# A change to a kernel

A Trainium2 kernel in Tile. Each change is traced through the code before it is run; then its result is given, and at the end why.

## The inputs

The reference program's inputs, by name, type and shape:

~~~text
L0_attn_hidden_states: float32 [8, 256, 256]
L0_attn_Wq: float32 [2048, 256]
L0_attn_Wk: float32 [2048, 256]
L0_attn_Wv: float32 [2048, 256]
L0_attn_Wg: float32 [2048, 256]
L0_attn_Wo: float32 [256, 2048]
L0_attn_Ws1: float32 [16, 256]
L0_attn_Ws2: float32 [1024, 16]
L0_attn_bs2: float32 [1024]
L0_attn_g_norm_weight: float32 [128]
L0_ffn_gate_W_packed: int32 [2048, 128]
L0_ffn_gate_scales: float32 [2048, 8]
L0_ffn_up_W_packed: int32 [2048, 128]
L0_ffn_up_scales: float32 [2048, 8]
L0_ffn_down_W_packed: int32 [256, 1024]
L0_ffn_down_scales: float32 [256, 64]
~~~

## The kernel

This version passes the check below. Lines that stand in the diff are not repeated here, as marked.

~~~python
from contextlib import ExitStack
import numpy as np
import concourse.bass as bass
import concourse.tile as tile
from concourse import mybir
from concourse._compat import with_exitstack
from concourse.masks import make_identity, make_upper_triangular
F32 = mybir.dt.float32
I32 = mybir.dt.int32
AF = mybir.ActivationFunctionType
ALU = mybir.AluOpType
AX = mybir.AxisListType
PSUM = bass.MemoryType.PSUM
P = 128
B, T, D = 8, 256, 256
H, DK, M = 16, 128, 64
MLP = 2048
NQ = MLP // 32 // 8
NTOK = B * T
G = 512
NG = NTOK // G
TC = G // P
EPS = 1e-5
CLAMP = 32.0
# ... lines 25 to 30 stand in the diff
    const = ctx.enter_context(tc.tile_pool(name="const", bufs=1))
# ... lines 32 to 42 stand in the diff
    mask = const.tile([P, 3 * P], F32, tag="mask", name="mask")
    tri, ones = mask[:, 0:P], mask[:, P : 2 * P]
    nhalf = const.tile([P, TC], F32, tag="nhalf", name="nhalf")
    bm2 = const.tile([P, 1], F32, tag="bm2", name="bm2")
    bm6 = const.tile([P, 1], F32, tag="bm6", name="bm6")
    cos = const.tile([P, T], F32, tag="cos", name="cos")
    sin = const.tile([P, T], F32, tag="sin", name="sin")
    w_s1 = const.tile([P, 2, 64], F32, tag="w_s1", name="w_s1")
    w_s2 = const.tile([64, H * M], F32, tag="w_s2", name="w_s2")
    one_at = const.tile([64, 1], F32, tag="one_at", name="one_at")
    gw = const.tile([P, 1], F32, tag="gw", name="gw")
    w_o = const.tile([P, H, D], F32, tag="w_o", name="w_o")
    w_gate = const.tile([P, 2, MLP], F32, tag="w_gate", name="w_gate")
    w_up = const.tile([P, 2, MLP], F32, tag="w_up", name="w_up")
# ... lines 57 to 62 stand in the diff
            out=res[:, g * TC : (g + 1) * TC, :],
# ... lines 64 to 72 stand in the diff
    for r in (0, 32):
# ... lines 74 to 83 stand in the diff
    make_upper_triangular(nc, mask[:, 2 * P : 3 * P])
    nc.gpsimd.memset(nhalf, -0.5)
# ... lines 86 to 91 stand in the diff
        rstd = ln.tile([P, TC], F32, tag="rstd", name="rstd")
        for i in range(TC):
            nc.vector.bn_stats(st[:, i, :], res[:, g * TC + i, :])
# ... lines 95 to 100 stand in the diff
                nc.vector.tensor_scalar(
                    xn[:, i, :], res[:, g * TC + h + i, :], mv[:, h + i, 0:1],
                    rstd[:, h + i : h + i + 1], ALU.subtract, ALU.mult,
                )
            yield
            ps = bank()
            for c in range(2):
                for i in range(2):
                    nc.tensor.transpose(
                        ps[:, (2 * c + i) * P : (2 * c + i + 1) * P], xn[:, i, c::2], ident
# ... lines 111 to 194 stand in the diff
                for i in (0, 2):
                    ffn_down(g, q, i)
# ... lines 197 to 202 stand in the diff
        for h in range(0, H, 4):
            nc.sync.dma_start(out=w_o[:, h : h + 4, :], in_=a["wo"][:, h : h + 4, :])
            nc.gpsimd.tensor_scalar(
                w_o[:, h : h + 4, :], w_o[:, h : h + 4, :], gw, 0.5, ALU.mult, ALU.mult
            )
    def low_rank(g):
        rT = p1.tile([64, G], F32, tag="rT", name="rT")
        ps = bank()
        for c in range(2):
            nc.tensor.matmul(
                ps[0:64, :], lhsT=w_s1[:, c, :], rhs=xT[:, c, g * G : (g + 1) * G],
                start=c == 0, stop=c == 1,
# ... lines 215 to 241 stand in the diff
            nc.tensor.matmul(ps[:, ts], lhsT=rT[0:17, ts], rhs=w_s2[0:17, ms], start=True, stop=True)
# ... lines 243 to 311 stand in the diff
                )
                nc.tensor.matmul(
                    ok[:, 2 * b + 1, mj], lhsT=at[:, P : 2 * P], rhs=es[:, 2 * b, mj],
                    start=True, stop=False,
                )
                nc.tensor.matmul(
# ... lines 318 to 486 stand in the diff
        np.arange(0, DK, 2, dtype=np.float32) / np.float32(DK)
    )
    ang = (pos[None, :] * inv[:, None].astype(np.float32)).astype(np.float32)
    c, s = np.cos(ang).astype(np.float32), np.sin(ang).astype(np.float32)
    return np.concatenate([c, c]), np.concatenate([-s, s])
def _layout(x):
    c = np.ascontiguousarray
    half = MLP // 2
    def pairs(ws):
        w = np.stack([w.T.reshape(P, 2, H // 2, 2 * DK) for w in ws])
        return c(w.transpose(3, 1, 0, 2, 4))
    def packed_in(w):
        return c(w.reshape(half, 2, -1).transpose(2, 1, 0).reshape(-1, MLP))
    cos, sin = _tables()
    n = {k: np.asarray(v) for k, v in x.items()}
    at, ff = "L0_attn_", "L0_ffn_"
    return {
        "x": c(n[at + "hidden_states"].reshape(NTOK, D)),
        "wqkvg": pairs([n[at + w] for w in ("Wq", "Wk", "Wv", "Wg")]),
        "wo": c(n[at + "Wo"].T.reshape(H, DK, D).transpose(1, 0, 2)),
        "ws1": c(np.pad(n[at + "Ws1"].T.reshape(P, 2, 1, 16), [(0, 0)] * 3 + [(0, 16)]).repeat(2, 2).reshape(P, 128)),
        "one_at": (np.arange(64) % 32 == 16).astype(np.float32).reshape(64, 1),
        "ws2": c(n[at + "Ws2"].T),
        "bs2": c(n[at + "bs2"].reshape(1, H * M)),
        "gw": c(n[at + "g_norm_weight"].reshape(DK, 1)),
        "gate": packed_in(n[ff + "gate_W_packed"]),
        "gate_s": packed_in(n[ff + "gate_scales"]),
        "up": packed_in(n[ff + "up_W_packed"]),
        "up_s": packed_in(n[ff + "up_scales"]),
        "down": c(n[ff + "down_W_packed"].T.reshape(8, P, D).transpose(1, 0, 2).reshape(P, MLP)),
        "down_s": c(n[ff + "down_scales"].T.reshape(8, NQ, D).transpose(1, 0, 2).reshape(NQ, MLP)),
        "cos": c(cos),
        "sin": c(sin),
    }
def kernel(**inputs):
    import concourse.bacc as bacc
    from concourse.bass_utils import run_bass_kernel_spmd
    nc = bacc.Bacc("TRN2", target_bir_lowering=False, num_devices=1)
    arrays, aps = {}, {}
    for name, v in _layout(inputs).items():
        key = f"in_{name}_dram"
        arrays[key] = v
        aps[name] = nc.dram_tensor(key, v.shape, mybir.dt.from_np(v.dtype), kind="ExternalInput").ap()
    out = nc.dram_tensor("out_0_dram", (NTOK, D), F32, kind="ExternalOutput").ap()
    with tile.TileContext(nc) as tc:
        layer_kernel(tc, aps, out)
    r = run_bass_kernel_spmd(nc, [arrays], core_ids=[0])
    return r.results[0]["out_0_dram"].reshape(B, T, D)
~~~

## The check

Each version is built for the chip and then run in the instruction-level simulator with its race detector on. The run must end, and the outputs must be finite and agree with the reference within bounds. A version can fail by a data race, a semaphore race, a deadlock, NaN or inf, wrong values, a read of memory that it has not written, or a refusal by the build. The simulator fills memory that was never written with NaN and refuses most reads of bytes that still belong to an earlier tile. Tile gives a tile its slot at its first write; tiles of one tag take their slots in the order in which the code first writes them, while other ready work may be reordered; a deadlock over slots is found when the kernel is built. The race detector takes semaphore waits and drains, with what follows from them, as order. Queue order serves between TensorE's matmuls and transposes, except in the row-tile case below; on another engine it does not order a compute instruction's write after an earlier compute instruction's read, whatever the distance. It also counts as data races, when nothing orders them, two engines on one PSUM bank and 32-partition quadrant, reads included; two matmuls from different row tiles of one tiling mode into one bank and quadrant; and two Pool instructions in which different Q7 cores both read or both write the same 16 partitions, the cores being counted from each operand's start partition. A wait on an engine's compute instruction covers its earlier compute instructions. Most reads of SBUF or PSUM bytes last written under another tensor's name are refused, padding included.

## Change 1, to the kernel above

~~~diff
--- before.py
+++ after.py
@@ -25,6 +25,23 @@
 SCALE = DK ** -0.5
 GELU_C = 0.7978845608028654
 GELU_A = 0.044715
+POS = {
+    "scores": (0.0, 0.04),
+    "turn": 0.07,
+    "softmax": 0.15,
+    "weights": (0.19, 0.22),
+    "low": 0.2,
+    "states": 0.3,
+    "outputs": (0.3, 0.36),
+    "back": (0.55, 0.6),
+    "close": (0.1, 0.25),
+    "rope": (0.4, 0.5, 0.6, 0.7),
+    "sums": 0.55,
+    "vg": (0.12, 0.33, 0.45, 0.65),
+}
+NORMS = {1: 1, 3: 2, 5: 3}
+LAST = [1.8, 2.0]
+DUE = [3, 6, 6, 7, 8, 9, 10, 11, 12, 12, 13, 14, 15, 16, 17, 18, 18, 19, 20, 21, 22, 23, 24]
 @with_exitstack
 def layer_kernel(ctx: ExitStack, tc: tile.TileContext, a: dict, out: bass.AP):
     nc = tc.nc
@@ -32,11 +49,35 @@
     ps_p = ctx.enter_context(tc.tile_pool(name="ps", bufs=8, space=PSUM))
     ln = ctx.enter_context(tc.tile_pool(name="ln", bufs=1))
     ff = ctx.enter_context(tc.tile_pool(name="ff", bufs=2))
-    aw = ctx.enter_context(tc.tile_pool(name="aw", bufs=2))
+    de = ctx.enter_context(tc.tile_pool(name="de", bufs=1))
+    aw = ctx.enter_context(tc.tile_pool(name="aw", bufs=1))
     p1 = ctx.enter_context(tc.tile_pool(name="p1", bufs=1))
     p2 = ctx.enter_context(tc.tile_pool(name="p2", bufs=2))
+    chains = []
+    held = {}
+    def need(*gens):
+        while any(c in chains for c in gens):
+            tick()
+    def tick():
+        for c in list(chains):
+            if next(c, chains) is chains:
+                chains.remove(c)
+    def new(pool, shape, tag, bufs=1, dtype=F32):
+        users = held.setdefault(tag, [])
+        if len(users) >= bufs:
+            need(*users[-bufs])
+        t = pool.tile(shape, dtype, tag=tag, name=tag, bufs=bufs)
+        users.append([])
+        at_tag[id(t)] = t, users[-1]
+        return t
+    at_tag = {}
+    def chain(gen, *tiles):
+        chains.append(gen)
+        for t in tiles:
+            at_tag[id(t)][1].append(gen)
+        return gen
     def bank():
-        return ps_p.tile([P, 512], F32, tag="ps", name="ps")
+        return new(ps_p, [P, 512], "ps", 8)
     res = const.tile([P, NTOK // P, D], F32, tag="res", name="res")
     xT = const.tile([P, 2, NTOK], F32, tag="xT", name="xT")
     ident = const.tile([P, P], F32, tag="ident", name="ident")
@@ -57,6 +98,7 @@
     w_down = const.tile([P, 2, MLP], F32, tag="w_down", name="w_down")
     w_dn = w_down.rearrange("p n (c d) -> p (n c) d", d=D)
     steps = [(g, hp) for g in range(NG) for hp in range(H // 2)]
+    N = len(steps)
     wts = {}
     def load_x(g):
         nc.sync.dma_start(
@@ -64,9 +106,10 @@
             in_=a["x"][g * G : (g + 1) * G, :].rearrange("(i p) d -> p i d", p=P),
         )
     def load_w(n, k):
-        w = aw.tile([P, 2, 2, 2 * DK], F32, tag=f"wts{k}", name=f"wts{k}")
-        nc.sync.dma_start(out=w, in_=a["wqkvg"][steps[n][1]][:, k : k + 2])
-        wts[n, k] = w
+        if n < N:
+            w = aw.tile([P, 2, 2, 2 * DK], F32, tag=f"wts{k}", name=f"wts{k}")
+            nc.sync.dma_start(out=w, in_=a["wqkvg"][steps[n][1]][:, k : k + 2])
+            wts[n, k] = w
     load_x(0)
     nc.sync.dma_start(out=w_s1.rearrange("p c f -> p (c f)"), in_=a["ws1"])
     nc.sync.dma_start(out=one_at, in_=a["one_at"])
@@ -74,10 +117,9 @@
         nc.sync.dma_start(out=w_s2[r : r + 16, :], in_=a["ws2"])
         nc.sync.dma_start(out=w_s2[r + 16 : r + 17, :], in_=a["bs2"])
     load_w(0, 0)
-    load_w(0, 2)
     nc.sync.dma_start(out=cos, in_=a["cos"])
     nc.sync.dma_start(out=sin, in_=a["sin"])
-    load_w(1, 0)
+    load_w(0, 2)
     make_identity(nc, ident)
     nc.gpsimd.memset(ones, 1.0)
     make_upper_triangular(nc, mask[:, 0:P])
@@ -86,6 +128,7 @@
     nc.gpsimd.memset(bm2, -2.0)
     nc.gpsimd.memset(bm6, -6.0)
     ctx.enter_context(tc.manual_schedule())
+    normed = {}
     def norm(g):
         st = ln.tile([P, TC, 6], F32, tag="st", name="st")
         mv = ln.tile([P, TC, 2], F32, tag="mv", name="mv")
@@ -95,6 +138,7 @@
             nc.vector.bn_aggr(mv[:, i, :], st[:, i, :])
         nc.vector.tensor_scalar(rstd, mv[:, :, 1], EPS, None, ALU.add)
         nc.gpsimd.tensor_tensor(rstd, rstd, nhalf, ALU.pow)
+        yield
         for h in (0, 2):
             xn = ln.tile([P, 2, D], F32, tag="xn", name="xn")
             for i in range(2):
@@ -111,84 +155,115 @@
                     )
             t = g * G + h * P
             nc.scalar.copy(xT[:, :, t : t + 2 * P], ps.rearrange("p (c t) -> p c t", c=2))
+            yield
     LD, CH = 512, 256
-    def decode():
-        for name, w in (("gate", w_gate), ("up", w_up), ("down", w_down)):
-            for l in range(0, MLP, LD):
-                pks = ff.tile([P, LD], I32, tag="f", name="pk", bufs=8)
-                scs = ff.tile([P, LD], F32, tag="f", name="sc", bufs=8)
-                nc.sync.dma_start(out=pks, in_=a[name][:, l : l + LD])
-                for r in range(8):
-                    nc.sync.dma_start(
-                        out=scs[16 * r : 16 * r + 16, :],
-                        in_=a[name + "_s"][r : r + 1, l : l + LD].to_broadcast([16, LD]),
-                    )
-                for o in range(0, LD, CH):
-                    part(pks[:, o : o + CH], scs[:, o : o + CH], w[:, :, l + o : l + o + CH])
-                    yield
-    def part(pk, sc, w):
-        u = ff.tile([P, 2, CH], I32, tag="f", name="u", bufs=8)
-        sg = ff.tile([P, 2, CH], I32, tag="f", name="sg", bufs=8)
-        nc.vector.tensor_scalar(u[:, 0, :], pk, 7, None, ALU.bitwise_and)
-        nc.vector.tensor_scalar(u[:, 1, :], pk, 4, 7, ALU.logical_shift_right, ALU.bitwise_and)
-        nc.vector.tensor_scalar(sg[:, 0, :], pk, 8, 28, ALU.bitwise_and, ALU.logical_shift_left)
-        nc.vector.tensor_scalar(sg[:, 1, :], pk, 128, 24, ALU.bitwise_and, ALU.logical_shift_left)
-        ra = ff.tile([P, 2, CH], F32, tag="f", name="ra", bufs=8)
-        rb = ff.tile([P, 2, CH], F32, tag="f", name="rb", bufs=8)
-        nc.scalar.activation(ra, u, AF.Relu, bias=bm2, scale=0.5)
-        nc.scalar.activation(rb, u, AF.Relu, bias=bm6)
-        nc.gpsimd.tensor_tensor(ra, ra, rb, ALU.add)
-        nc.vector.scalar_tensor_tensor(rb, u, 0.5, ra, ALU.mult, ALU.add)
-        nc.gpsimd.tensor_tensor(rb, rb, sc.unsqueeze(1).to_broadcast([P, 2, CH]), ALU.mult)
-        nc.vector.tensor_tensor(w.bitcast(I32), rb.bitcast(I32), sg, ALU.bitwise_xor)
+    packed = {}
+    parts = {}
+    def load_packed(m):
+        if m < 12:
+            q, name = m // 3, ("gate", "up", "down")[m % 3]
+            pk = new(de, [P, LD], "pk", 2, I32)
+            sc = new(de, [P, LD], "sc", 2)
+            nc.sync.dma_start(out=pk, in_=a[name][:, q * LD : (q + 1) * LD])
+            for r in range(8):
+                nc.sync.dma_start(
+                    out=sc[16 * r : 16 * r + 16, :],
+                    in_=a[name + "_s"][r : r + 1, q * LD : (q + 1) * LD].to_broadcast([16, LD]),
+                )
+            packed[m] = pk, sc
+    def decode(m, o):
+        if o == 0:
+            load_packed(m + 1)
+        q, w = m // 3, (w_gate, w_up, w_down)[m % 3]
+        pks, scs = packed[m]
+        pk, sc = pks[:, o : o + CH], scs[:, o : o + CH]
+        w = w[:, :, q * LD + o : q * LD + o + CH]
+        u, sg = (new(de, [P, 2, CH], k, 1, I32) for k in ("u", "sg"))
+        ra, rb = (new(de, [P, 2, CH], k, 1) for k in ("ra", "rb"))
+        def work():
+            nc.vector.tensor_scalar(u[:, 0, :], pk, 7, None, ALU.bitwise_and)
+            nc.vector.tensor_scalar(u[:, 1, :], pk, 4, 7, ALU.logical_shift_right, ALU.bitwise_and)
+            yield
+            nc.scalar.activation(ra, u, AF.Relu, bias=bm2, scale=0.5)
+            nc.scalar.activation(rb, u, AF.Relu, bias=bm6)
+            yield
+            nc.vector.tensor_scalar(sg[:, 0, :], pk, 8, 28, ALU.bitwise_and, ALU.logical_shift_left)
+            nc.vector.tensor_scalar(sg[:, 1, :], pk, 128, 24, ALU.bitwise_and, ALU.logical_shift_left)
+            nc.gpsimd.tensor_tensor(ra, ra, rb, ALU.add)
+            yield
+            nc.vector.scalar_tensor_tensor(rb, u, 0.5, ra, ALU.mult, ALU.add)
+            yield
+            nc.gpsimd.tensor_tensor(rb, rb, sc.unsqueeze(1).to_broadcast([P, 2, CH]), ALU.mult)
+            yield
+            yield
+            nc.vector.tensor_tensor(w.bitcast(I32), rb.bitcast(I32), sg, ALU.bitwise_xor)
+        parts[q, m, o] = chain(work(), pks, scs, u, sg, ra, rb)
     inter = {}
-    left = [MLP // P // 4 + H // 2 // 2] * NG
-    def added(g, i):
-        done[g, i] = done.get((g, i), 0) + 1
-        if done[g, i] == left[g]:
-            t = g * TC + i
+    done = {}
+    left = 4 + H // 2 // 2
+    def added(t):
+        done[t] = done.get(t, 0) + 1
+        if done[t] == left:
             nc.sync.dma_start(
                 out=out[t * P : (t + 2) * P, :].rearrange("(i p) d -> p i d", p=P),
                 in_=res[:, t : t + 2, :],
             )
-    done = {}
+    def add_to(t, ps):
+        r = res[:, t : t + 2, :]
+        nc.vector.tensor_tensor(r, ps, r, ALU.add)
+        added(t)
+        yield
     def ffn_block(g, n):
         gs = slice(g * G, (g + 1) * G)
         ns = slice(n * P, (n + 1) * P)
-        pg = bank()
+        if g == 0 and n % 4 == 0:
+            need(*(c for (q, _, _), c in parts.items() if q == n // 4))
+        pg = pgt = bank()
         for c in range(2):
             nc.tensor.matmul(
                 pg, lhsT=w_gate[:, c, ns], rhs=xT[:, c, gs], start=c == 0, stop=c == 1
             )
-        t = ff.tile([P, G], F32, tag="f", name="t", bufs=8)
-        nc.scalar.activation(t, pg, AF.Square)
-        nc.gpsimd.tensor_scalar(t, t, GELU_A, 1.0, ALU.mult, ALU.add)
-        nc.vector.tensor_tensor(t, pg, t, ALU.mult)
+        t = new(ff, [P, G], "t", 2)
+        def gated():
+            nc.scalar.activation(t, pg, AF.Square)
+            yield
+            nc.gpsimd.tensor_scalar(t, t, GELU_A, 1.0, ALU.mult, ALU.add)
+            yield
+            nc.vector.tensor_tensor(t, pg, t, ALU.mult)
+            yield
+            nc.scalar.activation(t, t, AF.Tanh, scale=GELU_C)
+            yield
+            nc.vector.scalar_tensor_tensor(t, t, 1.0, pg, ALU.add, ALU.mult)
+        first = chain(gated(), pgt, t)
         yield
         pu = bank()
         for c in range(2):
             nc.tensor.matmul(
                 pu, lhsT=w_up[:, c, ns], rhs=xT[:, c, gs], start=c == 0, stop=c == 1
             )
-        nc.scalar.activation(t, t, AF.Tanh, scale=GELU_C)
-        nc.vector.scalar_tensor_tensor(t, t, 1.0, pg, ALU.add, ALU.mult)
-        it = ff.tile([P, G], F32, tag="f", name="inter", bufs=8)
-        nc.vector.scalar_tensor_tensor(it, t, 0.5, pu, ALU.mult, ALU.mult)
-        inter[g, n] = it
+        it = new(ff, [P, G], "inter", 5)
+        def both():
+            while first in chains:
+                yield
+            nc.vector.scalar_tensor_tensor(it, t, 0.5, pu, ALU.mult, ALU.mult)
+            yield
+        inter[g, n] = it, chain(both(), t, it, pu)
     def ffn_down(g, q, i):
-        ps = bank().rearrange("p (i d) -> p i d", i=2)
+        need(*(inter[g, n][1] for n in range(4 * q, 4 * q + 4)))
+        pst = bank()
+        ps = pst.rearrange("p (i d) -> p i d", i=2)
         for k in range(2):
             for n in range(4 * q, 4 * q + 4):
                 nc.tensor.matmul(
-                    ps[:, k, :], lhsT=inter[g, n][:, (i + k) * P : (i + k + 1) * P],
+                    ps[:, k, :], lhsT=inter[g, n][0][:, (i + k) * P : (i + k + 1) * P],
                     rhs=w_dn[:, n, :], start=n % 4 == 0, stop=n % 4 == 3,
                 )
-        r = res[:, g * TC + i : g * TC + i + 2, :]
-        nc.vector.tensor_tensor(r, ps, r, ALU.add)
-        added(g, i)
+        chain(add_to(g * TC + i, ps), pst)
     def ffn():
-        for g in range(NG):
-            for q in range(4):
+        for q in range(4):
+            for g in range(NG):
+                for _ in normed.pop(g, ()):
+                    pass
                 for n in range(4 * q, 4 * q + 4):
                     yield from ffn_block(g, n)
                     yield
@@ -197,6 +272,7 @@
                     yield
     cos_b = cos.unsqueeze(1).to_broadcast([P, 2, T])
     sin_b = sin.unsqueeze(1).to_broadcast([P, 2, T])
+    of = {n: {} for n in range(N)}
     rTs = {}
     def load_wo():
         nc.sync.dma_start(out=gw, in_=a["gw"])
@@ -215,27 +291,12 @@
             )
         nc.scalar.activation(rT, ps[0:64, :], AF.Identity, bias=one_at)
         rTs[g] = rT
-    def rope(w, gs, tag):
-        ps = bank()
-        for c in range(2):
-            nc.tensor.matmul(ps, lhsT=w[:, c, :], rhs=xT[:, c, gs], start=c == 0, stop=c == 1)
-        y = p2.tile([P, 2, T], F32, tag=tag, name=tag)
-        z = p2.tile([P, 2, T], F32, tag="z", name="z")
-        pv = ps.rearrange("p (b t) -> p b t", b=2)
-        nc.scalar.copy(z[0:64], pv[64:128])
-        nc.scalar.copy(z[64:128], pv[0:64])
-        nc.vector.tensor_tensor(y, pv, cos_b, ALU.mult)
-        nc.gpsimd.tensor_tensor(z, z, sin_b, ALU.mult)
-        nc.gpsimd.tensor_tensor(y, y, z, ALU.add)
-        return y
-    def project_qk(n):
+    def states(n):
         g, hp = steps[n]
-        gs = slice(g * G, (g + 1) * G)
         ms = slice(hp * P, (hp + 1) * P)
-        w, rT, to = wts[n, 0], rTs[g], of[n]
-        es = to["es"] = p2.tile([P, TC, P], F32, tag="es", name="es")
-        esT = to["esT"] = p2.tile([P, G], F32, tag="esT", name="esT", bufs=3)
-        enz = to["enz"] = p2.tile([P, TC, P], F32, tag="enz", name="enz")
+        rT, to = rTs[g], of[n]
+        es = to["es"] = new(p1, [P, TC, P], "es")
+        esT = to["esT"] = new(p2, [P, G], "esT", 2)
         ps, psT = bank(), bank()
         for i in range(TC):
             ts = slice(i * P, (i + 1) * P)
@@ -243,69 +304,108 @@
             nc.tensor.matmul(
                 psT[:, ts], lhsT=w_s2[32:49, ms], rhs=rT[32:49, ts], start=True, stop=True
             )
-        for t, q in ((es.rearrange("p i m -> p (i m)"), ps), (esT, psT)):
-            nc.vector.tensor_scalar(t, q, CLAMP, -CLAMP, ALU.min, ALU.max)
-            nc.scalar.activation(t, t, AF.Exp)
+        def work():
+            both = ((es.rearrange("p i m -> p (i m)"), ps), (esT, psT))
+            for t, q in both:
+                nc.vector.tensor_scalar(t, q, CLAMP, -CLAMP, ALU.min, ALU.max)
+            yield
+            for t, q in both:
+                nc.scalar.activation(t, t, AF.Exp)
+        to["states"] = chain(work(), ps, psT, es, esT)
+    def sums(n):
+        to = of[n]
+        need(to["states"])
+        es = to["es"]
+        enz = to["enz"] = new(p1, [P, TC, P], "enz")
+        pst = bank()
+        ps = pst.rearrange("p (i m) -> p i m", m=P)
+        nc.tensor.matmul(ps[:, 0::2, :], lhsT=tri, rhs=es[:, 0::2, :], start=True, stop=True)
+        nc.tensor.matmul(ps[:, 1::2, :], lhsT=ones, rhs=es[:, 0::2, :], start=True, stop=False)
+        nc.tensor.matmul(ps[:, 1::2, :], lhsT=tri, rhs=es[:, 1::2, :], start=False, stop=True)
+        def work():
+            for i in range(TC):
+                nc.vector.reciprocal(enz[:, i, :], ps[:, i, :])
+                yield
+        to["sums"] = chain(work(), pst, enz)
+    def rope(n, j, which):
+        g, hp = steps[n]
+        w = wts[n, 0][:, which, :, j * DK : (j + 1) * DK]
+        ps = bank()
+        for c in range(2):
+            nc.tensor.matmul(
+                ps, lhsT=w[:, c, :], rhs=xT[:, c, g * G : (g + 1) * G], start=c == 0, stop=c == 1
+            )
+        tag = "qk"[which]
+        y = new(p2, [P, 2, T], tag, 2)
+        z = new(p2, [P, 2, T], "z", 2)
+        pv = ps.rearrange("p (b t) -> p b t", b=2)
+        def work():
+            nc.scalar.copy(z[0:64], pv[64:128])
+            nc.scalar.copy(z[64:128], pv[0:64])
+            nc.vector.tensor_tensor(y, pv, cos_b, ALU.mult)
+            yield
+            nc.gpsimd.tensor_tensor(z, z, sin_b, ALU.mult)
+            nc.gpsimd.tensor_tensor(y, y, z, ALU.add)
+        of[n][tag, j] = y, chain(work(), ps, y, z)
+    def value(n, i):
+        to = of[n]
+        if i == 0:
+            to["v"] = new(p2, [P, TC, 2 * DK], "v", 2)
+        v, (pst, ps) = to["v"], vg(n, 0, i)
+        def work():
+            nc.scalar.copy(v[:, i : i + 2, :], ps)
+            yield
+        to["v", i] = chain(work(), pst, v)
+    def gate(n, i):
+        to = of[n]
+        if i == 0:
+            to["sg"] = new(p2, [P, TC, 2 * DK], "sgate", 2)
+        s, (pst, ps) = to["sg"][:, i : i + 2, :], vg(n, 1, i)
+        def work():
+            nc.scalar.activation(s, ps, AF.Tanh, scale=0.5)
+            yield
+            nc.vector.scalar_tensor_tensor(s, s, 1.0, ps, ALU.add, ALU.mult)
+        to["sg", i] = chain(work(), pst, to["sg"])
+    def vg(n, which, i):
+        g, w = steps[n][0], wts[n, 2]
+        pst = bank()
+        ps = pst.rearrange("p (i d) -> p i d", i=2)
+        for k in range(2):
+            tt = slice(g * G + (i + k) * P, g * G + (i + k + 1) * P)
+            for c in range(2):
+                nc.tensor.matmul(
+                    ps[:, k, :], lhsT=xT[:, c, tt], rhs=w[:, which, c, :],
+                    start=c == 0, stop=c == 1,
+                )
+        return pst, ps
+    def masked(ts, pss):
+        for t, ps in zip(ts, pss):
+            nc.vector.tensor_tensor(t, ps[:, 0 : 3 * P], mask, ALU.mult)
         yield
-        to["q"], to["k"] = [], []
-        for j in range(2):
-            js = slice(j * DK, (j + 1) * DK)
-            to["q"].append(rope(w[:, 0, :, js], gs, "q"))
-            yield
-            to["k"].append(rope(w[:, 1, :, js], gs, "k"))
-            yield
-            if j == 0:
-                ps = bank().rearrange("p (i m) -> p i m", m=P)
-                nc.tensor.matmul(ps[:, 0::2, :], lhsT=tri, rhs=es[:, 0::2, :], start=True, stop=True)
-                nc.tensor.matmul(ps[:, 1::2, :], lhsT=ones, rhs=es[:, 0::2, :], start=True, stop=False)
-                nc.tensor.matmul(ps[:, 1::2, :], lhsT=tri, rhs=es[:, 1::2, :], start=False, stop=True)
-                for i in range(TC):
-                    nc.vector.reciprocal(enz[:, i, :], ps[:, i, :])
-                yield
-    def project_vg(n):
-        g, hp = steps[n]
-        w, to = wts[n, 2], of[n]
-        v = to["v"] = p2.tile([P, TC, 2 * DK], F32, tag="v", name="v")
-        sg = to["sg"] = p2.tile([P, TC, 2 * DK], F32, tag="sgate", name="sgate")
-        for which in (0, 1):
-            for i in range(0, TC, 2):
-                ps = bank().rearrange("p (i d) -> p i d", i=2)
-                for k in range(2):
-                    tt = slice(g * G + (i + k) * P, g * G + (i + k + 1) * P)
-                    for c in range(2):
-                        nc.tensor.matmul(
-                            ps[:, k, :], lhsT=xT[:, c, tt], rhs=w[:, which, c, :],
-                            start=c == 0, stop=c == 1,
-                        )
-                if which == 0:
-                    nc.scalar.copy(v[:, i : i + 2, :], ps)
-                else:
-                    s = sg[:, i : i + 2, :]
-                    nc.scalar.activation(s, ps, AF.Tanh, scale=0.5)
-                    nc.vector.scalar_tensor_tensor(s, s, 1.0, ps, ALU.add, ALU.mult)
-                yield
-    def scores(n):
-        q, k = of[n]["q"], of[n]["k"]
-        ats = of[n]["at"] = {}
+    def scores(n, j):
+        (q, qc), (k, kc) = of[n]["q", j], of[n]["k", j]
+        need(qc, kc)
+        pss, ats = [], []
+        for b in range(2):
+            ps = bank()
+            nc.tensor.matmul(
+                ps[:, 0:T], lhsT=k[:, b, 0:P], rhs=q[:, b, :], start=True, stop=True
+            )
+            nc.tensor.matmul(
+                ps[:, T : T + P], lhsT=k[:, b, P:T], rhs=q[:, b, P:T], start=True, stop=True
+            )
+            pss.append(ps)
+            ats.append(new(p2, [P, 3 * P], "at", 5))
+        of[n]["at", j] = ats, chain(masked(ats, pss), *ats, *pss)
+    def softmax(n):
+        to = of[n]
+        need(to["at", 0][1], to["at", 1][1], to["sums"])
+        es, enz = to["es"], to["enz"]
+        okt = bank()
+        ok = okt.rearrange("p (i m) -> p i m", m=P)
         for j in range(2):
             for b in range(2):
-                ps = bank()
-                nc.tensor.matmul(
-                    ps[:, 0:T], lhsT=k[j][:, b, 0:P], rhs=q[j][:, b, :], start=True, stop=True
-                )
-                nc.tensor.matmul(
-                    ps[:, T : T + P], lhsT=k[j][:, b, P:T], rhs=q[j][:, b, P:T],
-                    start=True, stop=True,
-                )
-                at = p2.tile([P, 3 * P], F32, tag="at", name="at", bufs=5)
-                nc.vector.tensor_tensor(at, ps[:, 0 : 3 * P], mask, ALU.mult)
-                ats[j, b] = at
-    def softmax(n):
-        ats, es, enz = of[n]["at"], of[n]["es"], of[n]["enz"]
-        ok = bank().rearrange("p (i m) -> p i m", m=P)
-        for j in range(2):
-            for b in range(2):
-                at, mj = ats[j, b], slice(j * M, (j + 1) * M)
+                at, mj = to["at", j][0][b], slice(j * M, (j + 1) * M)
                 nc.tensor.matmul(
                     ok[:, 2 * b, mj], lhsT=at[:, 0:P], rhs=es[:, 2 * b, mj],
                     start=True, stop=True,
@@ -318,169 +418,195 @@
                     ok[:, 2 * b + 1, mj], lhsT=at[:, 2 * P : 3 * P], rhs=es[:, 2 * b + 1, mj],
                     start=False, stop=True,
                 )
-        pr = of[n]["pr"] = p1.tile([P, TC * 2, M], F32, tag="pr", name="pr")
+        pr = to["pr"] = new(p1, [P, TC * 2, M], "pr")
         prf = pr.rearrange("p k m -> p (k m)")
         enzf = enz.rearrange("p i m -> p (i m)")
-        mx = p2.tile([P, TC * 2], F32, tag="mx", name="mx")
-        sm = p2.tile([P, TC * 2], F32, tag="smx", name="smx")
-        nc.vector.tensor_tensor(prf, ok.rearrange("p i m -> p (i m)"), enzf, ALU.mult)
-        nc.vector.tensor_reduce(mx, pr, AX.X, ALU.max)
-        nc.gpsimd.tensor_tensor(
-            pr, pr, mx.unsqueeze(2).to_broadcast([P, TC * 2, M]), ALU.subtract
-        )
-        nc.scalar.activation(prf, prf, AF.Exp, scale=SCALE)
-        nc.vector.tensor_reduce(sm, pr, AX.X, ALU.add)
-        nc.vector.reciprocal(sm, sm)
-        nc.gpsimd.tensor_tensor(prf, prf, enzf, ALU.mult)
-        nc.vector.tensor_tensor(
-            pr, pr, sm.unsqueeze(2).to_broadcast([P, TC * 2, M]), ALU.mult
-        )
+        mx = new(p2, [P, TC * 2], "mx", 2)
+        sm = new(p2, [P, TC * 2], "smx", 2)
+        eps = to["eps"] = new(p2, [P, TC * 2], "eps", 2)
+        def work():
+            nc.vector.tensor_tensor(prf, ok.rearrange("p i m -> p (i m)"), enzf, ALU.mult)
+            nc.vector.tensor_reduce(mx, pr, AX.X, ALU.max)
+            yield
+            nc.gpsimd.tensor_tensor(
+                pr, pr, mx.unsqueeze(2).to_broadcast([P, TC * 2, M]), ALU.subtract
+            )
+            yield
+            nc.scalar.activation(prf, prf, AF.Exp, scale=SCALE)
+            yield
+            nc.vector.tensor_reduce(sm, pr, AX.X, ALU.add)
+            nc.vector.scalar_tensor_tensor(eps, sm, EPS, sm, ALU.mult, ALU.mult)
+            yield
+            nc.gpsimd.tensor_tensor(prf, prf, enzf, ALU.mult)
+        to["softmax"] = chain(work(), okt, enz, pr, mx, sm, eps)
     def turn(n):
-        prf = of[n]["pr"].rearrange("p k m -> p (k m)")
+        to = of[n]
+        need(to["softmax"])
+        prf = to["pr"].rearrange("p k m -> p (k m)")
         ps = bank()
         for i in range(TC):
             nc.tensor.transpose(ps[:, i * P : (i + 1) * P], prf[:, i * P : (i + 1) * P], ident)
-        prT = of[n]["prT"] = p1.tile([P, G], F32, tag="prT", name="prT")
-        nc.scalar.copy(prT, ps)
-    def weights(n):
-        prT, esT = of[n]["prT"], of[n]["esT"]
-        wt = of[n]["wt"] = {}
+        prT = to["prT"] = new(p1, [P, G], "prT")
+        def work():
+            nc.scalar.copy(prT, ps)
+            yield
+        to["turn"] = chain(work(), ps, prT, to["pr"])
+    def weights(n, b):
+        to = of[n]
+        need(to["turn"])
+        prT, esT = to["prT"], to["esT"]
+        pss, wt = [bank(), bank()], []
+        t0 = b * T
+        for j in range(2):
+            wt.append(new(p2, [P, 3 * P], "at", 5))
+        for j in range(2):
+            mj = slice(j * M, (j + 1) * M)
+            nc.tensor.matmul(
+                pss[j][:, 0:T], lhsT=esT[mj, t0 : t0 + P], rhs=prT[mj, t0 : t0 + T],
+                start=True, stop=True,
+            )
+            nc.tensor.matmul(
+                pss[j][:, T : T + P], lhsT=esT[mj, t0 + P : t0 + T], rhs=prT[mj, t0 + P : t0 + T],
+                start=True, stop=True,
+            )
+        to["wt", b] = wt, chain(masked(wt, pss), *wt, *pss)
+    def outputs(n, j):
+        to = of[n]
+        need(to["wt", 0][1], to["wt", 1][1], *(to[k, i] for k in ("v", "sg") for i in (0, 2)))
+        v, sg, eps = to["v"], to["sg"], to["eps"]
+        pot = bank()
+        po = pot.rearrange("p (i d) -> p i d", d=DK)
         for b in range(2):
-            for j in range(2):
-                mj, t0 = slice(j * M, (j + 1) * M), b * T
-                ps = bank()
-                nc.tensor.matmul(
-                    ps[:, 0:T], lhsT=esT[mj, t0 : t0 + P], rhs=prT[mj, t0 : t0 + T],
-                    start=True, stop=True,
-                )
-                nc.tensor.matmul(
-                    ps[:, T : T + P], lhsT=esT[mj, t0 + P : t0 + T], rhs=prT[mj, t0 + P : t0 + T],
-                    start=True, stop=True,
-                )
-                wt[j, b] = p2.tile([P, 3 * P], F32, tag="at", name="wt", bufs=5)
-                nc.vector.tensor_tensor(wt[j, b], ps[:, 0 : 3 * P], mask, ALU.mult)
-    def outputs(n):
-        wt, v, sg = of[n]["wt"], of[n]["v"], of[n]["sg"]
-        ogs = of[n]["og"] = []
-        for j in range(2):
-            po = bank().rearrange("p (i d) -> p i d", d=DK)
-            for b in range(2):
-                w = wt[j, b]
-                v0 = v[:, 2 * b, j * DK : (j + 1) * DK]
-                v1 = v[:, 2 * b + 1, j * DK : (j + 1) * DK]
-                nc.tensor.matmul(po[:, 2 * b, :], lhsT=w[:, 0:P], rhs=v0, start=True, stop=True)
-                nc.tensor.matmul(
-                    po[:, 2 * b + 1, :], lhsT=w[:, P : 2 * P], rhs=v0, start=True, stop=False
-                )
-                nc.tensor.matmul(
-                    po[:, 2 * b + 1, :], lhsT=w[:, 2 * P : 3 * P], rhs=v1, start=False, stop=True
-                )
-            ss = p2.tile([P, TC], F32, tag="ss", name="ss")
-            og = p2.tile([P, TC, DK], F32, tag="og", name="og")
+            w = to["wt", b][0][j]
+            v0 = v[:, 2 * b, j * DK : (j + 1) * DK]
+            v1 = v[:, 2 * b + 1, j * DK : (j + 1) * DK]
+            nc.tensor.matmul(po[:, 2 * b, :], lhsT=w[:, 0:P], rhs=v0, start=True, stop=True)
+            nc.tensor.matmul(
+                po[:, 2 * b + 1, :], lhsT=w[:, P : 2 * P], rhs=v0, start=True, stop=False
+            )
+            nc.tensor.matmul(
+                po[:, 2 * b + 1, :], lhsT=w[:, 2 * P : 3 * P], rhs=v1, start=False, stop=True
+            )
+        ss = new(p2, [P, TC], "ss", 2)
+        og = new(p2, [P, TC, DK], "og", 2)
+        def work():
             for i in range(TC):
                 nc.scalar.activation(
                     og[:, i, :], po[:, i, :], AF.Square, accum_out=ss[:, i : i + 1]
                 )
-            nc.vector.tensor_scalar(ss, ss, 1.0 / DK, EPS, ALU.mult, ALU.add)
+            yield
+            nc.vector.scalar_tensor_tensor(ss, ss, 1.0 / DK, eps[:, j::2], ALU.mult, ALU.add)
             nc.gpsimd.tensor_tensor(ss, ss, nhalf, ALU.pow)
+            yield
+            yield
             for i in range(TC):
                 nc.vector.scalar_tensor_tensor(
                     og[:, i, :], po[:, i, :], ss[:, i : i + 1],
                     sg[:, i, j * DK : (j + 1) * DK], ALU.mult, ALU.mult,
                 )
-            ogs.append(og)
-    def turn_back(n):
-        ogT = of[n]["ogT"] = []
-        for j in range(2):
-            ps = bank()
-            for i in range(TC):
-                nc.tensor.transpose(ps[:, i * P : (i + 1) * P], of[n]["og"][j][:, i, :], ident)
-            to = p2.tile([P, G], F32, tag="ogT", name="ogT", bufs=4)
-            nc.scalar.copy(to, ps)
-            ogT.append(to)
-    def close(n):
+        to["og", j] = og, chain(work(), pot, ss, og, eps, sg)
+    def turn_back(n, j):
+        og, c = of[n]["og", j]
+        need(c)
+        ps = bank()
+        for i in range(TC):
+            nc.tensor.transpose(ps[:, i * P : (i + 1) * P], og[:, i, :], ident)
+        ogT = new(p2, [P, G], "ogT", 4)
+        def work():
+            nc.scalar.copy(ogT, ps)
+            yield
+        of[n]["ogT", j] = ogT, chain(work(), ps, ogT)
+    def close(n, i):
         g, hp = steps[n]
-        ogT = of[n - 1]["ogT"] + of[n]["ogT"]
-        for i in range(0, TC, 2):
-            ps = bank().rearrange("p (i d) -> p i d", i=2)
-            for k in range(2):
-                for hh in range(4):
-                    nc.tensor.matmul(
-                        ps[:, k, :], lhsT=ogT[hh][:, (i + k) * P : (i + k + 1) * P],
-                        rhs=w_o[:, (hp // 2) * 4 + hh, :], start=hh == 0, stop=hh == 3,
-                    )
-            r = res[:, g * TC + i : g * TC + i + 2, :]
-            nc.vector.tensor_tensor(r, ps, r, ALU.add)
-            added(g, i)
-            yield
-    N = len(steps)
-    of = {n: {} for n in range(N)}
-    DEC, FIRST = 3, 8
+        ogT = [of[m]["ogT", j] for m in (n - 1, n) for j in range(2)]
+        need(*(c for _, c in ogT))
+        pst = bank()
+        ps = pst.rearrange("p (i d) -> p i d", i=2)
+        for k in range(2):
+            for hh in range(4):
+                nc.tensor.matmul(
+                    ps[:, k, :], lhsT=ogT[hh][0][:, (i + k) * P : (i + k + 1) * P],
+                    rhs=w_o[:, (hp // 2) * 4 + hh, :], start=hh == 0, stop=hh == 3,
+                )
+        chain(add_to(g * TC + i, ps), pst)
+    FIRST = 2
     banks = NG * (MLP // P * 2 + 8)
-    weight = [0.0] * FIRST + [1.0] * (N - 1 - FIRST) + [1.5, 2.0]
-    decoding, feeding = decode(), ffn()
-    fed = 0
+    weight = [0.0] * FIRST + [1.0] * (N - 1 - FIRST) + LAST
+    feeding = ffn()
+    every = [(m, o) for m in range(12) for o in range(0, LD, CH)]
+    due = DUE
+    def norm_part(it):
+        next(it, None)
     for _ in norm(0):
         pass
+    load_packed(0)
     low_rank(0)
-    for _ in project_qk(0):
-        pass
+    states(0)
+    tick()
+    for j in range(2):
+        for which in range(2):
+            rope(0, j, which)
+            tick()
+            if j == 0 and which == 1:
+                sums(0)
+                tick()
+    load_w(1, 0)
     load_wo()
-    closing = iter(())
+    fed = 0
+    norms = {}
+    sent = 0
     for n in range(N + 1):
-        side = []
-        if n + 2 < N:
-            load_w(n + 2, 0)
-        if n + 1 < N:
-            load_w(n + 1, 2)
+        at = []
+        def put(place, f, *args):
+            at.append((place, len(at), f, args))
         if n < N:
             g, hp = steps[n]
-            if g + 1 < NG:
-                if hp == 0:
-                    load_x(g + 1)
-                if hp == 5:
-                    side += [norm(g + 1)] * 3
+            if n + 1 < N:
                 if hp == 7:
-                    low_rank(g + 1)
-        if n + 1 < N:
-            side += [project_qk(n + 1)] * 6
-        if n < N:
-            side += [project_vg(n)] * 4
+                    put(POS["low"], low_rank, g + 1)
+                put(POS["states"], states, n + 1)
+                for k, (j, which) in enumerate(((0, 0), (0, 1), (1, 0), (1, 1))):
+                    put(POS["rope"][k], rope, n + 1, j, which)
+                put(POS["rope"][3], load_w, n + 2, 0)
+                put(POS["sums"], sums, n + 1)
+            for k, (f, i) in enumerate(((value, 0), (value, 2), (gate, 0), (gate, 2))):
+                put(POS["vg"][k], f, n, i)
+            put(POS["vg"][3], load_w, n + 1, 2)
+            for j in range(2):
+                put(POS["scores"][j], scores, n, j)
+            put(POS["softmax"], softmax, n)
+            gn = NORMS.get(n)
+            if gn:
+                put(0.0, load_x, gn)
+                it = norm(gn)
+                normed[gn] = it
+                for k in range(5):
+                    put(0.3 + 0.12 * k, norm_part, it)
+        if n:
+            put(POS["turn"], turn, n - 1)
+            for k in range(2):
+                put(POS["weights"][k], weights, n - 1, k)
+                put(POS["outputs"][k], outputs, n - 1, k)
+                put(POS["back"][k], turn_back, n - 1, k)
+            if n % 2 == 1 and n > 1:
+                for k in range(2):
+                    put(POS["close"][k], close, n - 2, 2 * k)
+            if n == N:
+                for k in range(2):
+                    put(2.0, close, N - 1, 2 * k)
         upto = round(banks * sum(weight[: n + 1]) / sum(weight))
-        extra = [closing] * 2 + [feeding] * (upto - fed) + [decoding] * (DEC * (n < FIRST))
+        for k in range(upto - fed):
+            put((k + 0.5) / (upto - fed), lambda: next(feeding, None))
         fed = upto
-        closing = iter(())
-        mixed = [((i + 0.5) / len(x), k, x[i]) for k, x in enumerate((extra, side)) for i in range(len(x))]
-        order = [x for _, _, x in sorted(mixed, key=lambda e: e[:2])]
-        sent = 0
-        def fill(share):
-            nonlocal sent
-            upto = round(share * len(order))
-            for x in order[sent:upto]:
-                next(x, None)
-            sent = max(sent, upto)
-        if n < N:
-            scores(n)
-        fill(0.12)
-        if n:
-            turn(n - 1)
-        fill(0.2)
-        if n < N:
-            softmax(n)
-        fill(0.4)
-        if n:
-            weights(n - 1)
-        fill(0.52)
-        if n:
-            outputs(n - 1)
-        fill(0.9)
-        if n:
-            turn_back(n - 1)
-        fill(1.0)
-        if n and (n - 1) % 2 == 1:
-            closing = close(n - 1)
-    for _ in closing:
-        pass
+        upto = due[n] if n < len(due) else len(every)
+        for k in range(sent, upto):
+            put((k - sent + 0.3) / (upto - sent), decode, *every[k])
+        sent = max(sent, upto)
+        for _, _, f, args in sorted(at, key=lambda e: e[:2]):
+            f(*args)
+            tick()
+    while chains:
+        tick()
 def _tables():
     pos = np.arange(T, dtype=np.float32)
     inv = np.float32(1.0) / np.float32(10000.0) ** (
~~~

### Trace

1. The diff, hunk by hunk.
 - Constants: POS places, NORMS, LAST, DUE (23 entries).
 - Pools and helpers: `de` is added, `aw` goes to bufs=1, and `new`, `need`, `tick`, `chain` and `bank` (tag ps, 8) appear.
 - Loads: `load_w` gets a guard and its first calls are reordered.
 - `norm`: two more yields.
 - Decode: `load_packed` and `decode(m, o)`, tags pk, sc (2), u, sg, ra, rb (1).
 - `added`: keyed by t, with left = 8. `add_to` becomes a chain.
 - FFN: t (2), inter (5), and the loop is now q outer, g inner.
 - Attention: states, sums, rope, value, gate, scores, softmax, turn, weights, outputs, turn_back and close become issue plus chain. The softmax normalisation is replaced by `eps`.
 - Main loop: sorted `put` list.

2. Can `new` hand out a tile whose old holder still has later readers? It waits only for registered chains, so direct matmul readers must already have been issued.
 - Tag at, 5 slots. In iteration n, scores at 0.0 and 0.04 take four and softmax at 0.15 reads them. Weights(n-1) at 0.19 and 0.22 take four, and outputs at 0.3 and 0.36 read them. At most four are awaiting a reader.
 - es, 1 slot: softmax(n) at 0.15 precedes states(n+1) at 0.3.
 - esT, 2 slots: weights(n-1) at 0.22 precedes states(n+1).
 - enz: softmax(n)'s chain lists it, and sums(n+1) at 0.55 needs that chain.
 - pr: turn(n-1) at 0.07 comes before softmax(n).
 No slot cycle here.

3. ogT, 4 slots. At n=3, close(1) at 0.1 and 0.25 reads the tiles of 0 and 1, then turn_back(2) at 0.55 allocates. At n=31, close(29) reads 28 and 29. At n=32, turn_back(31) runs at 0.55 and 0.6, and close(31) at 2.0 reads 30 and 31. The order holds.

4. `aw` at one buffer: does a load overtake a reader? `put(POS["rope"][3], load_w, n + 2, 0)` shares place 0.7 with rope(n+1,1,1) but has a higher `len(at)`, so it sorts after. The load of (n+1,2) follows gate(n,2) at 0.65 the same way. In the prologue `load_w(1, 0)` follows all four ropes. Closed by the sort key.

5. Chains that depend on another: `both` yields while `first in chains`, and `first` is earlier in the list and always advances. `need` is called only from top-level functions, never from inside a generator, so `tick` does not re-enter a running one.

6. Banks: pgt is registered with `gated`, pu with `both`, okt with softmax's work, and pst with each add. norm and low_rank issue their bank reads directly. Row tiles: states sends rT[0:17] to ps and rT[32:49] to psT, and weights sends j=0 and j=1 to `pss[0]` and `pss[1]`. Different row tiles have different banks, which meets the PSUM rule of the Trainium skill on row tiles.

7. The eps algebra: po is now larger by sm per token and head. po / sqrt(sum/DK + EPS·sm²) equals the normalised form. pr index k is 2i+j, so `eps[:, j::2]` gives the four i of head j. The values agree, and sm is at most 64.

8. Norm timing under the q-outer FFN. banks = 4·(32+8) = 160, and the weights sum to 29 + 3.8 = 32.8. Cumulative steps are 5 at n=2, 10 at n=3, 15 at n=4, 20 at n=5, 24 at n=6 and 34 at n=8. Each (q, g) takes 8 + 2 = 10 steps. g=1 starts at step 11 (n=4), with norm(1) at n=1. g=2 starts at step 21 (n=6), with norm(2) at n=3. g=3 starts at step 31 (n=8), with norm(3) at n=5. Five `norm_part` calls at 0.3 to 0.78 reach the fifth yield, by which both xT copies are issued. xT is written before it is read.

9. Output count: four ffn_down and four close calls per t equal left = 8. The 160 steps end after the last ffn_down, and `while chains: tick()` flushes the adds.

10. Are the gate and up weights decoded before use? For q=0 the blocks n=0..3 read `w_gate[:, c, ns]`, columns 0..511. `decode` for q=0 writes columns 0..511 of both c. Six entries are due by n=1 (DUE = 3, 6). For q=1, step 41 falls in n=10, and 12 entries are due by n=8. For q=2, step 81 falls in n=18, with 18 due by n=15. For q=3, step 121 falls in n=26, with 24 due by n=22. Gate and up hold.

11. Does the same hold for down? `w_dn = w_down.rearrange("p n (c d) -> p (n c) d", d=D)` with w_down [P, 2, 2048] and D = 256 gives c = 8. Chunk k is therefore half k // 8, columns (k % 8)·256 onward. `ffn_down(g, 0, i)` uses `rhs=w_dn[:, n, :]` for n = 0..3, which is half 0, columns 0..1023. `decode(2, 0)` and `decode(2, 256)` write `w[:, :, q * LD + o : q * LD + o + CH]` with q = 0: columns 0..511 of both halves, chunks 0, 1, 8 and 9. Chunks 2 and 3 come from m=5, entries 10 and 11 of `every`.

12. When is m=5 issued? Due counts are 3, 6, 6, 7, 8, 9, 10, 11, 12 for n = 0..8. Entry 10 is issued at n=7 and entry 11 at n=8. ffn_down(0, 0, 0) and (0, 0, 2) are steps 9 and 10, issued in iteration 3, when at most entry 6 has been issued. Does `need` help? It gathers only `parts` with q == 0, and m=5 carries q=1 and has not been called. Nothing else writes w_down: it is a const tile filled only by decode.

13. Could the host layout move the chunks? `_layout` is unchanged: `"down"` lays 8 packed chunks across 2048 columns, the low nibble to half 0 and the high nibble to half 1, matching the even/odd split of `packed_in`. w_dn[2] really needs columns 512..767. The schedule is manual and in code order, and Tile cannot order a read after a write that is traced later. So the matmul with n=2 reads bytes of w_down never written. g=1 repeats this in iteration 5.

14. Weighing: slots, banks, norm order and eps close. The premature read of w_down chunks 2 and 3 in iteration 3 is certain on every schedule. It is forecast to be met first, as a read of never-written memory. The NaN it would carry through PSUM into res is the consequence, and the second possible label.

Verdict before the run: it reads memory that it has not written, or goes out of bounds (chance of passing: 4 in 100).

### Result

The version read memory that it had not written, or went out of bounds.

~~~text
RuntimeError: Attempt to read data for sbuf tensor w_down_95 (id: 22) accessed memory that's uninitialized
~~~

## Trying a fix

Steps 11 to 13 found it: w_down_95 in the message is `w_down`, whose chunks 2 and 3 await m=5. The repair makes the hidden order of gate, up and `inter` agree with the chunks each down decode supplies, so q-outer order and DUE stay.

~~~diff
--- before.py
+++ after.py
@@ -257,5 +257,6 @@
                 nc.tensor.matmul(
                     ps[:, k, :], lhsT=inter[g, n][0][:, (i + k) * P : (i + k + 1) * P],
-                    rhs=w_dn[:, n, :], start=n % 4 == 0, stop=n % 4 == 3,
+                    rhs=w_dn[:, n % 4 // 2 * 8 + 2 * q + n % 2, :],
+                    start=n % 4 == 0, stop=n % 4 == 3,
                 )
         chain(add_to(g * TC + i, ps), pst)
@@ -623,5 +624,5 @@
         return c(w.transpose(3, 1, 0, 2, 4))
     def packed_in(w):
-        return c(w.reshape(half, 2, -1).transpose(2, 1, 0).reshape(-1, MLP))
+        return c(w.reshape(4, half // 4, 2, -1).transpose(3, 0, 2, 1).reshape(-1, MLP))
     cos, sin = _tables()
     n = {k: np.asarray(v) for k, v in x.items()}
~~~

Group q now reads chunks 2q, 2q+1, 8+2q and 9+2q, all written by m=3q+2, which `need` finishes first. Block n=4q+2h+b holds hidden rows 2(256q+128b+p)+h, exactly the row of half h, chunk 2q+b, so the values should agree. Shapes, tiles and instruction counts do not change. The main risk is a second fault in the new chains, hidden until now because the run stopped in iteration 3. Chance of passing: 83 in 100.

The patched version passed the check.

The run confirms the new column order together with the chunk index; it was not run on a chip. The patch cures the fault: each `ffn_down` reads chunks that its own quarter decodes. It adds no wait and gives up no overlap; only the chunk index in `ffn_down` and the host order of the gate and up columns change. Neither hunk was tested alone. `need` in `ffn_block` still sees only registered parts, so `DUE` must register each quarter before its first block.

## Why change 1 failed

The deciding rule, that bytes must be written before they are read, comes from the check. `need` can wait only for chains that are already registered, so it gives no protection against a decode that the code issues later.

The old kernel had the same `w_dn` indexing, but `FIRST = 8` gave FFN zero weight while 3·8 = 24 parts, all of them, were issued. By the code a chip would be harmed as well: the matmul precedes the decode in program order, so it would multiply leftover SBUF bytes (not run).

The trace in hindsight. The forecast was right, by the real cause. Steps 11 and 12 decided it: the chunk map of `w_dn` against the `DUE` counts. The recount agrees: 160 steps over weight 32.8 gives 10 by n=3 and 20 by n=5, so steps 9 and 10 lie in iteration 3 and group 1 repeats the read in iteration 5.

One reason in step 5 is false: `need` is also called inside generators, by `ffn_block` and by `ffn` through `ffn_down`, and through `bank` in `norm`. Its conclusion stands, since `feeding` and the `norm` generators are never put in `chains`, and no generator that is in `chains` calls `need`, so `tick` cannot re-enter a running one.

The failing run settled the doubt over a slot cycle, since it had been built, and in the simulator only the doubt over `w_down`, since it stopped there. The schedule, slot and eps closures of steps 2 to 9 gain support from the patched version, which passed with those lines unchanged.

To carry over. When a change overlaps a weight's preparation with its use in portions, map each portion's written columns and each use's read columns through every view such as `w_dn`. Check this for each weight separately, since gate and up can line up by quarter while down does not.
